# A change to a kernel

A Trainium2 kernel in raw Bass. Each change is traced through the code before it is run; then its result is given, and at the end why.

## The inputs

The reference program's inputs, by name, type and shape:

~~~text
x: float32 [64, 128, 256]
adj: int32 [64, 128, 128]
L0_gnn_ln1_g: float32 [256]
L0_gnn_ln1_b: float32 [256]
L0_gnn_ln2_g: float32 [256]
L0_gnn_ln2_b: float32 [256]
L0_gnn_wq: float32 [256, 256]
L0_gnn_bq: float32 [256]
L0_gnn_wk: float32 [256, 256]
L0_gnn_bk: float32 [256]
L0_gnn_wv: float32 [256, 256]
L0_gnn_bv: float32 [256]
L0_gnn_wo: float32 [256, 256]
L0_gnn_bo: float32 [256]
L0_gnn_w1: float32 [256, 1024]
L0_gnn_b1: float32 [1024]
L0_gnn_w2: float32 [1024, 256]
L0_gnn_b2: float32 [256]
L1_gnn_Wq: float32 [256, 256]
L1_gnn_Wk: float32 [256, 256]
L1_gnn_Wv: float32 [256, 256]
L1_gnn_Wo: float32 [256, 256]
L1_gnn_bo: float32 [256]
L1_gnn_gamma: float32 [256]
L1_gnn_beta: float32 [256]
~~~

## The kernel

This version passes the check below. Parts that the changes do not touch are left out, as marked.

~~~python
import concourse.bass as bass
from concourse import mybir
from contextlib import ExitStack
GRAPHS, NODES, D = 64, 128, 256
HEADS = 8
HD = D // HEADS
HIDDEN = 4 * D
PER = 4
GROUPS = GRAPHS // PER + 1
TOK = PER * NODES
KT = D // 128
HT = HIDDEN // 128
HPT = 128 // HD
# ... lines 14 to 21 left out
def size(g):
    return 2 if isinstance(g, int) and g in (0, GROUPS - 1) else PER
def pairs(g):
    return range(size(g) // 2)
def graph0(g):
    return 0 if isinstance(g, int) and g == 0 else PER * g - 2
def pair0(g):
    return 0 if isinstance(g, int) and g == 0 else 2 * g - 1
def ln0(g):
    return 0 if isinstance(g, int) and g == 0 else 13 * g - 6
def ln_end(g):
    return ln0(g) + 3 * size(g) + 1
def is_last(g):
    return isinstance(g, int) and g == GROUPS - 1
# ... lines 36 to 39 left out
def build(nc, x, adj, ln1_g, ln1_b, ln2_g, ln2_b, wq, bq, wk, bk, wv, bv, wo, bo, w1, b1, w2, b2,
# ... lines 41 to 49 left out
    with ExitStack() as ctx:
        def sb(name, shape, dt=f32):
            return ctx.enter_context(nc.sbuf_tensor(name, shape, dt))
        def sem(name):
            return ctx.enter_context(nc.semaphore(name))
# ... lines 55 to 88 left out
        p_s = sb("p_s", [128, HPT, 4, NODES])
        neg_max = sb("neg_max", [128, HPT, 4])
        psum = sb("psum", [128, HPT, 4])
        rsum = sb("rsum", [128, HPT, 4])
# ... lines 93 to 98 left out
        x2 = sb("x2", [128, PER, D])
# ... lines 100 to 102 left out
        vo = sb("vo", [128, PER, D])
        p1 = sb("p1", [128, PER, NODES])
# ... lines 105 to 114 left out
        def by_blocks(g):
            return not (isinstance(g, int) and g < 2)
# ... lines 117 to 119 left out
        def blocks_done(g, q, r):
            return 4 * (pair0(g) - pair0(2) + q) + r + 1
# ... lines 122 to 134 left out
        l1_T = {"wq1": x1_b2[:, 0:KT, :], "wk1": x1_b2[:, KT:2 * KT, :], "wv1": x2[:, KT:2 * KT, :]}
        bv_cols = x1[:, KT, :].rearrange("p (t n) -> p t n", t=KT)
        lns = {n: dict(stats=sb(f"stats{n}", [128, PER, 6]), mv=sb(f"mv{n}", [128, PER, 2]),
                       ve=sb(f"ve{n}", [128, PER]), rstd=sb(f"rstd{n}", [128, PER])) for n in (1, 2, 3, 4)}
        def ln_of(n, g):
            return lns[4 if n == 3 and is_last(g) else n]
# ... lines 141 to 147 stand in the diff
                            t=(7, 4), s1=5, vo=(6,), p1=7, av1=(6,)),
                       dict(nx=(4, 7), k=(5, 6), q=(5, 4), v=(6, 4), av=(0, 2), wo=(1, 3)),
                       dict(nx=(7, 5), k=(5, 6), q=(5, 6)))
        l1_bank, l1_mm_bank = (4, 6, 5), (7, 4)
        def at(n, g):
            if isinstance(g, int) and g < len(first_banks):
# ... lines 154 to 180 left out
        pe_s, pe_pT, pe_av, pe_wo = sem("pe_s"), sem("pe_pT"), sem("pe_av"), sem("pe_wo")
        pe_n2T = sem("pe_n2T")
        pe_up, pe_down = sem("pe_up"), sem("pe_down")
# ... lines 184 to 187 left out
        act_k, act_q, act_v = sem("act_k"), sem("act_q"), sem("act_v")
        act_p, act_pT = sem("act_p"), sem("act_pT")
        act_attn, act_wo, dve_wo = sem("act_attn"), sem("act_wo"), sem("dve_wo")
        act_n2T = sem("act_n2T")
        act_h, act_h_hi = sem("act_h"), sem("act_h_hi")
        act_x2T, act_x2T_hi = sem("act_x2T"), sem("act_x2T_hi")
        act_t, act_vo = sem("act_t"), sem("act_vo")
        act_p1, act_p1T = sem("act_p1"), sem("act_p1T")
# ... lines 196 to 201 stand in the diff
        dve_n2T = sem("dve_n2T")
        dve_h = sem("dve_h")
        dve_x2 = sem("dve_x2")
        dve_x2T = sem("dve_x2T")
        dve_t, dve_vo = sem("dve_t"), sem("dve_vo")
        dve_s1, dve_r1 = sem("dve_s1"), sem("dve_r1")
# ... lines 208 to 222 left out
        def _(sp):
            def load_x(g):
                if not (isinstance(g, int) and g <= 1):
                    sp.wait_ge(ln_dve[1], ln0(g))
                    sp.wait_ge(pool_xbo, g)
                sp.dma_start(xs[:, 0:size(g), :], group_of(x, "n d", g)).then_inc(x_load, 16)
            def load_adj(g):
                sp.wait_ge(pool_bias, g)
                sp.dma_start(adj_i[:, 0:size(g), :], group_of(adj, "n k", g)).then_inc(adj_load, 16)
# ... lines 232 to 236 left out
            def store_blocks(g, q):
                sp.wait_ge(dve_blocks, blocks_done(g, q, HPT - 1))
                for a in range(NODES // 32):
                    sp.dma_start(parked[q].rearrange("r b j a x -> j (r b) a x")[:, :, a, :],
                                 pT[32 * a:32 * a + 32, :, :, :].rearrange("p r b x -> p (r b) x")).then_inc(park_store[q], 16)
            def load_blocks(g, q):
                for u in pairs(g):
                    sp.wait_ge(park_store[u], 64 * g - 64)
                sp.dma_start(pT_of[q][:, :, :, :].rearrange("p r a x -> p r (a x)"),
                             parked[q].rearrange("r b j a x -> (b j) r (a x)")).then_inc(park_load[q], 16)
            def load_row(dst, src, signal):
                sp.dma_start(dst[:, :], src.rearrange("(a d) -> a d", a=1).to_broadcast([128, D])).then_inc(signal, 16)
# ... lines 249 to 262 left out
            load_adj(1)
            for i in range(2):
                load_weight("w2", w2_raw[i], w2[HIDDEN // 2 * i:HIDDEN // 2 * (i + 1)])
            for dst, src in row_loads:
# ... lines 267 to 291 stand in the diff
                sp.dma_start(out[graph0(GROUPS - 2) + 2 * q:graph0(GROUPS - 2) + 2 * q + 2].rearrange("b n d -> n b d"),
                             y[:, of_pair(q), :]).then_inc(out_store, 16)
            for b in range(2):
                sp.wait_ge(dve_out, PER + b + 1)
                sp.dma_start(out[GRAPHS - 2 + b], home("y", GROUPS - 1)[:, b, :]).then_inc(out_store, 16)
            sp.wait_ge(out_store, 16 * (GROUPS + 2))
        @block.tensor
        def _(pe):
# ... lines 300 to 352 left out
            def l1_transpose(i):
                pe.wait_ge(w_load["l1"], L1_ALL)
                pe.wait_ge(*((dve_nxT, 4), (act_k, 4), (dve_h, 4))[i])
# ... lines 356 to 372 left out
                    last.then_inc(pe_l1_mm, 1)
            def norm_transpose(g):
                if isinstance(g, int) and g == 2:
# ... lines 376 to 382 stand in the diff
                    last.then_inc(pe_nxT, 1)
            def project_k(g, m):
                if isinstance(g, int) and g <= 2:
# ... lines 386 to 406 left out
            def project_v(g, q):
                if q == 0:
                    pe.wait_ge(dve_nxT, 2 * g + 2)
                if isinstance(g, int) and g == 1:
                    pe.wait_ge(*((act_l1, 2), (dve_h, 3))[q])
                elif isinstance(g, int) and g == 2 and q == 1:
                    pe.wait_ge(act_p1T, 1)
                elif not (isinstance(g, int) and g < 3):
                    pe.wait_ge(*((dve_x1, pair0(g) - 1), (dve_vo, g - 2))[q])
                for b in (2 * q, 2 * q + 1):
                    for t in range(KT):
                        last = mm3(bank[at("v", g)[q]][:, row(b)], both(nxT, ALL, t, nodes(b)), both(wv_p, ALL, t),
                                   t == 0, t == KT - 1)
                last.then_inc(pe_v, 1)
            def scores(g, q):
                if q == 0:
                    pe.wait_ge(act_k, 2 * g + 2)
# ... lines 424 to 430 stand in the diff
                    pe.wait_ge(dve_x1, pair0(g))
                else:
                    pe.wait_ge(act_pT, 2 * pair0(g) + 2)
                    pe.wait_ge(dve_pT, 2 * pair0(g) + 2)
                for place in range(4):
                    b, t = 2 * q + place // 2, place % 2
                    for r in range(HPT):
                        part = slice(HD * r, HD * r + HD)
# ... lines 439 to 441 left out
            def p_transpose(g, q):
                for r in range(HPT):
                    pe.wait_ge(dve_p, 4 * (pair0(g) + q) + r + 1)
                    for place in range(4):
                        last = tr(bank[r][:, nodes(place)], p_s[:, r, place, :], ident[:, :])
                    last.then_inc(pe_pT, 1)
# ... lines 448 to 453 stand in the diff
                pe.wait_ge(act_v, pair0(g) + q + 1)
                for place in range(4):
                    b, t = 2 * q + place // 2, place % 2
                    for r in range(HPT):
                        last = mm(bank[at("av", g)[q]][HD * r:HD * r + HD, nodes(place)], v[:, b, HPT * t + r, :],
                                  pT_part(g, q, r, place), start=True, stop=True, tile_position=(0, HD * r))
                last.then_inc(pe_av, 1)
            def out_project(g, q):
                if isinstance(g, int) and g == 0:
                    pe.wait_ge(dve_wo, 1)
                pe.wait_ge(dve_attn, pair0(g) + q + 1)
                for b in range(2):
                    for t in range(KT):
                        last = mm3(bank[at("wo", g)[q]][:, row(b)], both(avT_of[q], ALL, 2 * b + t), both(wo_p, ALL, t),
                                   t == 0, t == KT - 1)
                last.then_inc(pe_wo, 1)
            def n2_transpose(g, B):
# ... lines 471 to 478 stand in the diff
                        last = tr(bank[at("n2", g)[t]][:, nodes(b)], nx[:, b, 128 * t:128 * t + 128], ident[:, :])
                    last.then_inc(pe_n2T, 1)
            def mlp_up(g, j, A):
                if j == 0:
                    pe.wait_ge(dve_n2T, 2 * g + 2)
                if is_last(g):
                    if j >= 4:
                        pe.wait_ge(dve_h, HT * g + j - 3)
# ... lines 487 to 491 left out
                elif j == 2:
                    pe.wait_ge(dve_y, graph0(g) - 2 if not isinstance(g, int) or g > 1 else graph0(g))
# ... lines 494 to 497 left out
                elif j >= 4:
                    pe.wait_ge(dve_h, HT * g + j - 3)
# ... lines 500 to 503 left out
            def mlp_down(g, q, graphs=(0, 1)):
                if q == 0 and graphs[0] == 0:
                    pe.wait_ge(dve_h, HT * g + (7 if isinstance(g, int) and g == 0 else 5))
                for b in [2 * q + i for i in graphs]:
                    for i in range(HT):
                        j = hidden(g, i)
                        if b == 0:
                            pe.wait_ge(dve_h, HT * g + i + 1)
                        last = mm3(bank[at("down", g)[q]][:, row(b)], both(hT, ALL, j, nodes(b)), both(w2_p, ALL, j),
                                   i == 0, i == HT - 1)
                if graphs[-1] == 1:
                    last.then_inc(pe_down, 1)
            def last_down(g, b, tiles):
                if b == 0 and tiles[0] == 0:
                    pe.wait_ge(dve_h, HT * g + 5)
                for j in tiles:
                    if b == 0:
                        pe.wait_ge(dve_h, HT * g + j + 1)
# ... lines 522 to 525 left out
            def x2_transpose(g):
                pe.wait_ge(dve_x2, pair0(g) + (size(g) if is_last(g) else size(g) // 2))
                if isinstance(g, int) and g == 0:
                    pe.wait_ge(dve_lo, SPLIT["vo1"])
                for t in range(KT):
                    for b in range(size(g)):
                        last = tr(bank[at("x2", g)[t]][:, nodes(b)], home("x2", g)[:, b, 128 * t:128 * t + 128], ident[:, :])
# ... lines 533 to 547 stand in the diff
                    for t in range(KT):
                        last = mm(bank[at("s1", g)][:, nodes(b)], home("tT", g)[:, t, nodes(b)], home("x2T_f", g)[:, t, nodes(b)],
                                  start=(t == 0), stop=(t == KT - 1))
                last.then_inc(pe_s1, 1)
            def vo_project(g, q, P):
                if isinstance(g, int) and g == 0:
# ... lines 554 to 561 stand in the diff
                                   t == 0, t == KT - 1)
                last.then_inc(pe_vo, 1)
            def p1_transpose(g):
                pe.wait_ge(act_p1, graph0(g) + size(g))
                if isinstance(g, int) and g == GROUPS - 2:
# ... lines 567 to 587 left out
            def turn(gp, ga, gb):
# ... lines 589 to 592 left out
                mlp_up(gb, 7, True)
                project_k(gp, 0)
# ... lines 595 to 614 stand in the diff
                if size(gp) > 2:
                    project_v(gp, 1)
# ... lines 617 to 622 left out
            def first_turn():
# ... lines 624 to 631 left out
                pe.wait_ge(dve_x1, 2)
# ... lines 633 to 648 left out
                out_project(1, 1)
                project_q(2, 1)
# ... lines 651 to 663 stand in the diff
                mlp_up(gb, 4, True)
                attend(ga, 0)
                mlp_up(gb, 5, True)
                mlp_up(gb, 6, True)
                out_project(ga, 0)
# ... lines 669 to 671 left out
                mlp_down(gb, 1)
                for j in range(4):
                    mlp_up(ga, j, False)
                x2_transpose(gb)
                for j in range(4, HT):
# ... lines 677 to 683 stand in the diff
                last_down(ga, 1, range(2, HT))
                pe.wait_ge(dve_vo, gb)
                attend1(gb, 0)
                x2_transpose(ga)
                vo_project(gb, 1, False)
# ... lines 689 to 695 stand in the diff
                attend1(ga, 0)
            pe.wait_ge(pool_ident, 2)
# ... lines 698 to 739 left out
        def _(act):
            run = nc.scalar.activation
# ... lines 742 to 760 left out
            def layer1_high(k):
                w, scale = ((qk1_p, SCALE1), (vo1_p, 1.0))[k]
                act.wait_ge(pe_l1_mm, 1 + k)
                run(w[0][:, :, :], bank[l1_mm_bank[k]][:, :].rearrange("p (m d) -> p m d", m=KT), ACT.Copy,
                    scale=scale).then_inc(act_hi, 1)
            def l1_copy(i, n):
                act.wait_ge(pe_l1, 1 + i)
                run(l1_T[n], bank[l1_bank[i]][:, :].rearrange("p (c d) -> p c d", c=KT), ACT.Identity).then_inc(act_l1, 1)
# ... lines 769 to 772 left out
            def k_copy(g, t):
# ... lines 774 to 778 left out
                run(kT[:, t, toks(g)], bank[at("k", g)[t]][:, toks(g)], ACT.Identity, bias=cols["bk"][:, t:t + 1]).then_inc(act_k, 1)
            def q_copy(g, t):
                act.wait_ge(pe_q, 2 * g + t + 1)
                run(qT[:, t, toks(g)], bank[at("q", g)[t]][:, toks(g)], ACT.Identity, bias=cols["bq"][:, t:t + 1]).then_inc(act_q, 1)
            def v_copy(g, q):
                act.wait_ge(pe_v, pair0(g) + q + 1)
                act.wait_ge(pe_av, pair0(g) - 1 if q == 0 and not (isinstance(g, int) and g < 2) else pair0(g))
                identity(v[:, of_pair(q), :, :],
# ... lines 787 to 794 stand in the diff
                act.wait_ge(pe_pT, 4 * (pair0(g) + q) + r + 1)
                run(pT_of[q][:, r, :, :], bank[r][:, :].rearrange("p (h n) -> p h n", h=4), ACT.Identity).then_inc(act_pT, 1)
            def high_wo():
                act.wait_ge(w_load["wo"], 16)
                run(wo_p[0][:, :, :], raw["wo"], ACT.Copy).then_inc(act_wo, 1)
            def attn_high(g, q):
                act.wait_ge(pe_av, pair0(g) + q + 1)
                act.wait_ge(pe_wo, pair0(g))
                identity(avT_of[q][0], bank[at("av", g)[q]][:, :].rearrange("p (h n) -> p h n", h=4)).then_inc(act_attn, 1)
            def n2T_copy(g):
                for t in range(KT):
                    act.wait_ge(pe_n2T, 2 * g + t + 1)
                    identity(n2T[0][:, t, toks(g)], bank[at("n2", g)[t]][:, toks(g)]).then_inc(act_n2T, 1)
            def gelu(g, i):
                j = hidden(g, i)
                if isinstance(g, int) and g == 0:
                    act.wait_ge(pe_up, 2 * (j // 2) + 2)
                    if j % 2:
                        act.wait_ge(dve_h, i - 1)
                else:
                    act.wait_ge(pe_up, HT * g + j + 1)
                h = up_place(g, j)
                run(h, h, ACT.Gelu, bias=cols["b1"][:, j:j + 1]).then_inc(act_h, 1)
                act.wait_ge(act_h, HT * g + i + 1)
                act.wait_ge(pe_down, pair0(g))
                identity(hT[0][:, j, toks(g)], h).then_inc(act_h_hi, 1)
            def x2T_copy(g):
                for t in range(KT):
                    act.wait_ge(pe_x2T, 2 * g + t + 1)
                    identity(home("x2T_f", g)[:, t, toks(g)], bank[at("x2", g)[t]][:, toks(g)]).then_inc(act_x2T, 1)
# ... lines 825 to 828 left out
            def last_x2T(g):
                for t in range(KT):
                    act.wait_ge(pe_x2T, 2 * g + t + 1)
                    identity(home("x2T", g)[0][:, t, toks(g)], bank[at("x2", g)[t]][:, toks(g)]).then_inc(act_x2T_hi, 1)
                for t in range(KT):
                    act.wait_ge(dve_x2T, 2 * g + t + 1)
                    identity(home("x2T_f", g)[:, t, toks(g)], bank[at("x2", g)[t]][:, toks(g)]).then_inc(act_x2T, 1)
            def t_copy(g):
                act.wait_ge(pe_t, 2 * g + 1)
                run(home("tT", g)[:, 0, toks(g)], bank[at("t", g)[0]][:, toks(g)], ACT.Identity).then_inc(act_t, 1)
            def exps1(g):
                act.wait_ge(dve_s1, g + 1)
# ... lines 841 to 845 left out
            def vo_copy(g, q=0):
                act.wait_ge(pe_vo, pair0(g) + q + 1)
                run(home("vo", g)[:, of_pair(q), :], bank[at("vo", g)[q]][:, :].rearrange("p (b d) -> p b d", b=2), ACT.Identity).then_inc(act_vo, 1)
# ... lines 849 to 852 left out
            def turn(gp, ga, gb):
                whole = size(gp) > 2
# ... lines 855 to 858 left out
                for j in range(5, HT):
                    gelu(gb, j)
                k_copy(gp, 0)
                k_copy(gp, 1)
                run(probe[:, :], minus_half[:, 0:1], ACT.Exp)
# ... lines 864 to 887 stand in the diff
                    v_copy(gp, 1)
            def first_turn():
                run(probe[:, :], minus_half[:, 0:1], ACT.Gelu)
# ... lines 891 to 914 left out
                q_copy(2, 1)
                t_copy(0)
# ... lines 917 to 930 stand in the diff
                gelu(gb, 1)
                for j in range(2, 5):
                    gelu(gb, j)
                attn_high(ga, 0)
                for j in range(5, HT):
# ... lines 936 to 998 left out
        def _(dve):
            V = nc.vector
# ... lines 1001 to 1045 left out
            def l1_low(k, n, w, scale):
                dve.wait_ge(act_hi, SPLIT[n])
                low(w[1][:, :, :], bank[l1_mm_bank[k]][:, :].rearrange("p (m d) -> p m d", m=KT), w[0][:, :, :],
                    scale).then_inc(dve_lo, 1)
            def sums(n, g, src, graphs):
                for b in graphs:
                    V.bn_stats(ln_of(n, g)["stats"][:, b, :], src[:, b, :]).then_inc(ln_dve[n], 1)
            def moments(n, g):
# ... lines 1054 to 1056 left out
                for b in range(k):
                    V.bn_aggr(t["mv"][:, b, :], t["stats"][:, b, :]).then_inc(s, 1)
                dve.wait_ge(s, ln0(g) + 2 * k)
                dve.wait_ge(ln_pool[n], g)
                V.tensor_scalar(t["ve"][:, 0:k], t["mv"][:, 0:k, 1], EPS, None, ALU.add).then_inc(s, 1)
            def normed(n, g, src, dst):
# ... lines 1063 to 1065 left out
                for b in range(size(g)):
                    V.tensor_scalar(dst[:, b, :], src[:, b, :], t["mv"][:, b, 0:1], t["rstd"][:, b:b + 1],
                                    ALU.subtract, ALU.mult).then_inc(s, 1)
# ... lines 1069 to 1076 left out
            def norm1(g):
                if not (isinstance(g, int) and g < 2):
                    dve.wait_ge(pe_n2T, 2 * g - 2)
                normed(1, g, x_of(g), nx)
            def nxT_low(g):
                for t in range(KT):
                    dve.wait_ge(act_nxT, 2 * g + t + 1)
                    low(nxT[1][:, t, toks(g)], bank[at("nx", g)[t]][:, toks(g)], nxT[0][:, t, toks(g)]).then_inc(dve_nxT, 1)
            def biased(g, q, r):
# ... lines 1086 to 1109 stand in the diff
                    else:
                        dve.wait_ge(park_store[0], 64 * g - 64)
                V.transpose(pT[:, r, :, :].rearrange("p b (l i) -> p l b i", l=4),
                            p_s[:, r, :, :].rearrange("p l (b j) -> p l b j", j=32)).then_inc(dve_blocks, 1)
            def pT_copy(g, q, r):
                dve.wait_ge(pe_pT, 4 * (pair0(g) + q) + r + 1)
                V.tensor_copy(pT_of[q][:, r, :, :], bank[r][:, :].rearrange("p (h n) -> p h n", h=4)).then_inc(dve_pT, 1)
# ... lines 1117 to 1119 left out
            def attn_low(g, q):
                dve.wait_ge(act_attn, pair0(g) + q + 1)
                low(avT_of[q][1], bank[at("av", g)[q]][:, :].rearrange("p (h n) -> p h n", h=4),
                    avT_of[q][0]).then_inc(dve_attn, 1)
            def residual1(g, q, B):
# ... lines 1125 to 1129 left out
                V.tensor_tensor(x1[:, of_pair(q), :], bank[at("wo", g)[q]][:, :].rearrange("p (b d) -> p b d", b=2),
                                x_bo[:, of_pair(q), :], ALU.add).then_inc(dve_x1, 1)
            def sums2(g, q):
                dve.wait_ge(dve_x1, pair0(g) + q + 1)
# ... lines 1134 to 1137 left out
            def n2T_low(g):
                for t in range(KT):
                    dve.wait_ge(act_n2T, 2 * g + t + 1)
                    low(n2T[1][:, t, toks(g)], bank[at("n2", g)[t]][:, toks(g)], n2T[0][:, t, toks(g)]).then_inc(dve_n2T, 1)
            def h_low(g, i):
                j = hidden(g, i)
                dve.wait_ge(act_h_hi, HT * g + i + 1)
                low(hT[1][:, j, toks(g)], up_place(g, j), hT[0][:, j, toks(g)]).then_inc(dve_h, 1)
# ... lines 1146 to 1149 left out
                V.tensor_tensor(home("x2", g)[:, b, :], bank[at("down", g)[b]][:, 0:D], x1_b2[:, b, :], ALU.add).then_inc(dve_x2, 1)
            def residual2(g, q):
                dve.wait_ge(pe_down, pair0(g) + q + 1)
                if q == 0:
                    dve.wait_ge(pool_x1b, g + 1)
                    dve.wait_ge(dve_y, graph0(g))
                V.tensor_tensor(home("x2", g)[:, of_pair(q), :], bank[at("down", g)[q]][:, :].rearrange("p (b d) -> p b d", b=2),
                                x1_b2[:, of_pair(q), :], ALU.add).then_inc(dve_x2, 1)
            def x2T_low(g):
                for t in range(KT):
                    dve.wait_ge(act_x2T_hi, 2 * g + t + 1)
                    x_p = home("x2T", g)
                    low(x_p[1][:, t, toks(g)], bank[at("x2", g)[t]][:, toks(g)], x_p[0][:, t, toks(g)]).then_inc(dve_x2T, 1)
# ... lines 1163 to 1170 left out
                    last = V.tensor_tensor_reduce(home("p1", g)[:, b, :], bank[at("s1", g)][:, NODES * b:NODES * b + NODES],
                                                  pen1[:, b, :], -1.0, -3.0 * MASKED, ALU.add, ALU.min, neg_max1[:, b:b + 1])
                last.then_inc(dve_s1, 1)
            def vo_copy(g, q=1):
                dve.wait_ge(pe_vo, pair0(g) + q + 1)
                V.tensor_copy(vo[:, of_pair(q), :], bank[at("vo", g)[q]][:, :].rearrange("p (b d) -> p b d", b=2)).then_inc(dve_vo, 1)
# ... lines 1177 to 1179 left out
            def residual3(g, q):
# ... lines 1181 to 1187 left out
                for b in (2 * q, 2 * q + 1):
                    if is_last(g):
                        dve.wait_ge(pe_av1, pair0(g) + b + 1)
                    V.scalar_tensor_tensor(out=home("y", g)[:, b, :], in0=av1_place(g, b),
                                           scalar=rsum1[:, b:b + 1], in1=home("x2", g)[:, b, :],
                                           op0=ALU.mult, op1=ALU.add).then_inc(dve_y, 1)
# ... lines 1194 to 1199 left out
            def end_sums(u):
# ... lines 1201 to 1203 left out
                for b in (2 * q, 2 * q + 1):
                    V.bn_stats(ln_of(3, g)["stats"][:, b, :], home("y", g)[:, b, :]).then_inc(end_dve, 1)
            def end_moments(u):
# ... lines 1207 to 1209 left out
                dve.wait_ge(ln_pool[3], GROUPS - 2)
                dve.sem_inc(stand_dve, 1)
                for b in (2 * q, 2 * q + 1):
                    V.bn_aggr(t["mv"][:, b, :], t["stats"][:, b, :]).then_inc(end_dve, 1)
                dve.wait_ge(end_dve, 7 * u + 4)
                V.tensor_scalar(t["ve"][:, of_pair(q)], t["mv"][:, of_pair(q), 1], EPS, None, ALU.add).then_inc(end_dve, 1)
            def end_gained(u):
# ... lines 1217 to 1219 left out
                for b in (2 * q, 2 * q + 1):
                    V.scalar_tensor_tensor(out=o[:, b, :], in0=o[:, b, :], scalar=t["mv"][:, b, 0:1], in1=rows["gamma"][:, :],
                                           op0=ALU.subtract, op1=ALU.mult).then_inc(end_dve, 1)
            def end_shifted(u):
# ... lines 1224 to 1227 left out
                for b in (2 * q, 2 * q + 1):
                    V.scalar_tensor_tensor(out=o[:, b, :], in0=o[:, b, :], scalar=t["rstd"][:, b:b + 1], in1=rows["beta"][:, :],
                                           op0=ALU.mult, op1=ALU.add).then_inc(dve_out, 1)
            def turn(gp, ga, gb, gc):
                whole = size(gp) > 2
# ... lines 1233 to 1294 stand in the diff
                divided(1, 0, 2)
                l1_low(0, "qk1", qk1_p, SCALE1)
                divided(1, 0, 3)
# ... lines 1298 to 1330 left out
                biased(2, 0, 0)
                biased(2, 0, 1)
                norm2(1)
                biased1(0)
                biased(2, 0, 2)
                biased(2, 0, 3)
# ... lines 1337 to 1349 stand in the diff
                h_low(gb, 0)
                moments(3, gc)
                h_low(gb, 1)
                h_low(gb, 2)
                attn_low(ga, 0)
# ... lines 1355 to 1449 left out
        def _(pool):
            P = nc.gpsimd
# ... lines 1452 to 1457 left out
            def rstd(n, g):
                k = size(g)
                pool.wait_ge(ln_dve[n], ln0(g) + 2 * k + 1)
                t = ln_of(n, g)
                P.tensor_tensor(t["rstd"][:, 0:k], t["ve"][:, 0:k], minus_half[:, 0:k], ALU.pow).then_inc(ln_pool[n], 1)
# ... lines 1463 to 1466 left out
                P.tensor_tensor(t["rstd"][:, of_pair(q)], t["ve"][:, of_pair(q)], minus_half[:, of_pair(q)], ALU.pow).then_inc(end_pool, 1)
            def adjacency(g):
                k = size(g)
                pool.wait_ge(adj_load, 16 * g + 16)
                pool.wait_ge(pool_adj_f, g)
                pool.sem_inc(stand_pool, 1)
                P.tensor_copy(adj_g[:, 0:k, :], adj_i[:, 0:k, :]).then_inc(pool_adj, 1)
                pool.wait_ge(pool_adj, g + 1)
                pool.sem_inc(stand_pool, 1)
                P.tensor_scalar(pen0[:, 0:k, :], adj_g[:, 0:k, :], 0.0, MASKED, ALU.is_le, ALU.mult).then_inc(pool_pen0, 1)
            def edges(g):
                k = size(g)
                pool.wait_ge(pool_adj, g + 1)
                pool.wait_ge(pool_bias, g)
                pool.sem_inc(stand_pool, 1)
                P.tensor_scalar(adj_s[:, 0:k, :], adj_g[:, 0:k, :], 0.1, None, ALU.mult).then_inc(pool_edge, 1)
                pool.wait_ge(pool_edge, 2 * g + 1)
                P.tensor_tensor(adj_s[:, 0:k, :], adj_s[:, 0:k, :], adj_g[:, 0:k, :], ALU.mult).then_inc(pool_edge, 1)
            def bias(g):
                k = size(g)
                pool.wait_ge(dve_s, 4 * pair0(g))
                pool.wait_ge(pool_pen0, g + 1)
                pool.wait_ge(pool_edge, 2 * g + 2)
                P.tensor_tensor(bias0[:, 0:k, :], adj_s[:, 0:k, :], pen0[:, 0:k, :], ALU.add).then_inc(pool_bias, 1)
            def mask1(g):
                k = size(g)
                pool.wait_ge(dve_s1, g)
                pool.wait_ge(pool_adj_f, g + 1)
                pool.sem_inc(stand_pool, 1)
                P.tensor_scalar(pen1[:, 0:k, :], adj_f[:, 0:k, :], 0.0, MASKED, ALU.is_equal, ALU.mult).then_inc(pool_pen1, 1)
            def move_up(g):
                k = size(g)
                pool.wait_ge(pool_adj, g + 1)
                pool.wait_ge(pool_pen1, g)
                pool.sem_inc(stand_pool, 1)
                P.tensor_copy(adj_f[:, 0:k, :], adj_g[:, 0:k, :]).then_inc(pool_adj_f, 1)
            def first_x_plus_bo():
                pool.wait_ge(ln_dve[1], ln_end(0))
                pool.wait_ge(dve_shift, 7)
                P.tensor_tensor(x_bo[:, 0:2, :], x_bo[:, 0:2, :], row_of("bo", 2), ALU.add).then_inc(pool_xbo, 1)
            def x_plus_bo(g):
                k = size(g)
                pool.wait_ge(x_load, 16 * g)
                pool.wait_ge(dve_x1, pair0(g))
                P.tensor_tensor(x_bo[:, 0:k, :], xs[:, 0:k, :], row_of("bo", k), ALU.add).then_inc(pool_xbo, 1)
            def x1_plus_b2(g):
                k = size(g)
                pool.wait_ge(dve_x1, pair0(g) + k // 2)
                if isinstance(g, int) and g == 0:
                    pool.wait_ge(row_load, ROWS_ALL)
                    pool.wait_ge(pe_l1_mm, 1)
                else:
                    pool.wait_ge(dve_x2, pair0(g))
                P.tensor_tensor(x1_b2[:, 0:k, :], x1[:, 0:k, :], row_of("b2", k), ALU.add).then_inc(pool_x1b, 1)
            def x2_plus_bo(g):
                k = size(g)
                pool.wait_ge(pe_x2T, 2 * g + 2)
                x = home("x2", g)
                P.tensor_tensor(x[:, 0:k, :], x[:, 0:k, :], row_of("bo1", k), ALU.add).then_inc(pool_x2b, 1)
            def gain(g, graphs):
                pool.wait_ge(ln_dve[3], ln_end(g) - size(g) + graphs)
                o = home("y", g)
                P.tensor_tensor(o[:, 0:graphs, :], o[:, 0:graphs, :], row_of("gamma", graphs), ALU.mult).then_inc(pool_out, 1)
            def offset(g, graphs):
# ... lines 1531 to 1551 stand in the diff
            def last_turn(ga, gb, gc):
                rstd(3, gc)
                pool.wait_ge(ln_dve[3], ln_end(gc))
                gain(gc, size(gc))
                offset(gc, size(gc))
                rstd(2, ga)
                pool.wait_ge(ln_dve[2], ln_end(ga))
# ... lines 1559 to 1570 left out
            pool.wait_ge(ln_dve[1], ln_end(1))
            first_x_plus_bo()
            adjacency(1)
            edges(1)
            bias(1)
            rstd(2, 0)
            pool.wait_ge(ln_dve[2], ln_end(0))
            x_plus_bo(1)
# ... lines 1579 to 1585 stand in the diff
            turn(GROUPS - 1, GROUPS - 2, GROUPS - 3, GROUPS - 4)
            last_turn(GROUPS - 1, GROUPS - 2, GROUPS - 3)
# ... lines 1588 to 1606 left out
~~~

## The check

Each version is built for the chip and then run in the instruction-level simulator with its race detector on. The run must end, and the outputs must be finite and agree with the reference within bounds. A version can fail by a data race, a semaphore race, a deadlock, NaN or inf, wrong values, a read of memory that it has not written, or a refusal by the build. The simulator fills memory that was never written with NaN and refuses most reads of bytes that still belong to an earlier tile.

## Change 1, to the kernel above

~~~diff
--- before.py
+++ after.py
@@ -141,7 +141,7 @@
         bank = [ctx.enter_context(nc.psum_tensor(f"bank{i}", [128, 512], f32)) for i in range(8)]
         up_bank = (4, 5, 6, 7)
         usual_banks = dict(nx=(0, 1), k=(2, 3), q=(0, 1), v=(6, 7), av=(6, 7), wo=(6, 7), up=up_bank, down=(4, 5),
-                           n2=(4, 5), x2=(4, 5), t=(4, 5), s1=7, vo=(6, 7), p1=6, av1=(6, 7))
+                           n2=(4, 5), x2=(4, 5), t=(4, 5), s1=5, vo=(6, 7), p1=6, av1=(6, 7))
         own_banks = dict(nx=(0, 1), k=(2, 3), q=(0, 1), v=(6,), av=(0,), wo=(1,), up=(0, 1, 2, 3), down=(0, 1),
                          n2=(2, 3), x2=(2, 3), t=(4, 5), s1=1, vo=(0,), p1=3, av1=(2, 1))
         first_banks = (dict(nx=(6, 7), k=(5, 6), q=(5, 4), v=(6,), av=(0,), wo=(1,), n2=(4, 5), down=(6,), x2=(7, 4),
@@ -196,6 +196,7 @@
         ln_dve = {n: sem(f"ln{n}_dve") for n in (1, 2, 3)}
         dve_nxT = sem("dve_nxT")
         dve_s, dve_r, dve_p = sem("dve_s"), sem("dve_r"), sem("dve_p")
+        pool_p = sem("pool_p")
         dve_blocks = sem("dve_blocks")
         park_store, park_load = [sem(f"park_store{q}") for q in range(2)], [sem(f"park_load{q}") for q in range(2)]
         dve_pT, dve_attn, dve_x1 = sem("dve_pT"), sem("dve_attn"), sem("dve_x1")
@@ -267,25 +268,27 @@
                 load_row(dst, src, row_load)
             load_adj(2)
             load_x(2)
+            load_adj(3)
             store_blocks(2, 0)
-            load_adj(3)
             load_x(3)
-            def turn(gp, ga, gc):
-                store_blocks(ga, 1)
-                load_blocks(ga, 0)
-                load_blocks(ga, 1)
+            store_blocks(2, 1)
+            for q in range(2):
+                load_blocks(2, q)
+            def turn(gp, gc):
                 if not is_last(gp):
                     load_adj(gp + 1)
                 store(gc)
                 store_blocks(gp, 0)
                 if not is_last(gp):
                     load_x(gp + 1)
-            turn(3, 2, 0)
+                    store_blocks(gp, 1)
+                for q in pairs(gp):
+                    load_blocks(gp, q)
+            turn(3, 0)
             with sp.Fori(3, GROUPS - 3) as g:
-                turn(g + 1, g, g - 2)
-            turn(GROUPS - 2, GROUPS - 3, GROUPS - 5)
-            turn(GROUPS - 1, GROUPS - 2, GROUPS - 4)
-            load_blocks(GROUPS - 1, 0)
+                turn(g + 1, g - 2)
+            turn(GROUPS - 2, GROUPS - 5)
+            turn(GROUPS - 1, GROUPS - 4)
             store(GROUPS - 3)
             for q in range(2):
                 sp.wait_ge(dve_out, 2 * q + 2)
@@ -376,7 +379,7 @@
                     pe.wait_ge(dve_l1, 1)
                 pe.wait_ge(ln_dve[1], ln_end(g))
                 if not (isinstance(g, int) and g < 3):
-                    pe.wait_ge(dve_p, 4 * pair0(g))
+                    pe.wait_ge(act_p, 4 * pair0(g))
                 for t in range(KT):
                     for b in range(size(g)):
                         last = tr(bank[at("nx", g)[t]][:, nodes(b)], nx[:, b, 128 * t:128 * t + 128], ident[:, :])
@@ -424,7 +427,7 @@
                     pe.wait_ge(act_q, 2 * g + 2)
                 if by_blocks(g):
                     if q == 1:
-                        pe.wait_ge(dve_p, 4 * pair0(g) + 4)
+                        pe.wait_ge(act_p, 4 * pair0(g) + 4)
                     elif isinstance(g, int) and g == 2:
                         pe.wait_ge(dve_x1, pair0(g))
                 elif q == 0:
@@ -448,6 +451,8 @@
             def attend(g, q):
                 if by_blocks(g):
                     pe.wait_ge(park_load[q], 16 * g - 16)
+                    if not is_last(g):
+                        pe.wait_ge(dve_h, HT * g - HT + 7 + q)
                 else:
                     pe.wait_ge(act_pT, 2 * (pair0(g) + q) + 2)
                     pe.wait_ge(dve_pT, 2 * (pair0(g) + q) + 2)
@@ -471,8 +476,7 @@
                 if B:
                     pe.wait_ge(act_t, g)
                     pe.wait_ge(dve_t, g)
-                    if isinstance(g, int) and g == 1:
-                        pe.wait_ge(dve_s1, g)
+                    pe.wait_ge(dve_s1, g)
                 pe.wait_ge(ln_dve[2], ln_end(g))
                 for t in range(KT):
                     for b in range(size(g)):
@@ -533,15 +537,15 @@
                     last.then_inc(pe_x2T, 1)
             def t_project(g):
                 pe.wait_ge(dve_x2T, 2 * g + 2)
+                if is_last(g):
+                    pe.wait_ge(dve_s1, g)
                 for m in range(KT):
                     for t in range(KT):
                         last = mm3(bank[at("t", g)[m]][:, toks(g)], both(qk1_p, ALL, t, nodes(m)),
                                    both(home("x2T", g), ALL, t, toks(g)),
                                    t == 0, t == KT - 1)
                     last.then_inc(pe_t, 1)
-            def scores1(g, A):
-                if A:
-                    pe.wait_ge(dve_x1, pair0(g + 1) + size(g + 1) // 2)
+            def scores1(g):
                 pe.wait_ge(act_t, g + 1)
                 pe.wait_ge(dve_t, g + 1)
                 for b in range(size(g)):
@@ -554,8 +558,8 @@
                     pe.wait_ge(dve_lo, SPLIT["vo1"])
                 if P and q == 0:
                     pe.wait_ge(act_v, pair0(g + 2) + 1)
-                if q == 1:
-                    pe.wait_ge(dve_s1, g + 1)
+                if P and q == 1:
+                    pe.wait_ge(dve_x1, pair0(g + 1) + size(g + 1) // 2)
                 for b in (2 * q, 2 * q + 1):
                     for t in range(KT):
                         last = mm3(bank[at("vo", g)[q]][:, row(b)], both(home("x2T", g), ALL, t, nodes(b)), both(vo1_p, ALL, t),
@@ -595,20 +599,21 @@
                 project_k(gp, 1)
                 project_q(gp, 0)
                 project_q(gp, 1)
-                mlp_down(gb, 0)
-                scores(gp, 0)
                 attend(ga, 0)
                 attend(ga, 1)
-                mlp_down(gb, 1)
+                scores(gp, 0)
+                mlp_down(gb, 0)
+                mlp_down(gb, 1, (0,))
                 if size(gp) > 2:
                     scores(gp, 1)
+                mlp_down(gb, 1, (1,))
+                out_project(ga, 0)
                 x2_transpose(gb)
-                out_project(ga, 0)
                 out_project(ga, 1)
+                project_v(gp, 0)
                 t_project(gb)
-                project_v(gp, 0)
-                scores1(gb, True)
                 vo_project(gb, 0, True)
+                scores1(gb)
                 vo_project(gb, 1, True)
                 n2_transpose(ga, True)
                 p1_transpose(gb)
@@ -651,13 +656,13 @@
                 t_project(0)
                 scores(2, 0)
                 pe.wait_ge(act_q, 6)
-                scores1(0, False)
+                scores1(0)
                 vo_project(0, 0, False)
                 n2_transpose(1, True)
                 p1_transpose(0)
+                scores(2, 1)
                 project_v(2, 1)
                 attend1_pairs(0)
-                scores(2, 1)
             def last_turn(ga, gb):
                 for j in range(4):
                     mlp_up(gb, j, True)
@@ -677,7 +682,7 @@
                     mlp_up(ga, j, False)
                 t_project(gb)
                 vo_project(gb, 0, False)
-                scores1(gb, False)
+                scores1(gb)
                 last_down(ga, 0, range(0, HT))
                 last_down(ga, 1, range(0, 2))
                 p1_transpose(gb)
@@ -689,7 +694,7 @@
                 t_project(ga)
                 pe.wait_ge(act_vo, gb + 1)
                 attend1(gb, 1)
-                scores1(ga, False)
+                scores1(ga)
                 vo_project(ga, 0, False)
                 p1_transpose(ga)
                 pe.wait_ge(act_vo, ga + 1)
@@ -787,8 +792,15 @@
                          bank[at("v", g)[q]][:, :].rearrange("p (b h d) -> p b h d", b=2, h=HEADS)).then_inc(act_v, 1)
             def exps(g, q, r):
                 act.wait_ge(dve_s, 4 * (pair0(g) + q) + r + 1)
+                if by_blocks(g):
+                    if q == 1:
+                        act.wait_ge(dve_blocks, blocks_done(g, 0, r))
+                    elif r == 0:
+                        act.wait_ge(pe_av, pair0(g))
                 for place in range(4):
-                    last = run(bank[r][:, NODES * place:NODES * place + NODES], p_s[:, r, place, :], ACT.Exp, scale=-1.0,
+                    scored, part = bank[r][:, NODES * place:NODES * place + NODES], p_s[:, r, place, :]
+                    to, of = (part, scored) if by_blocks(g) else (scored, part)
+                    last = run(to, of, ACT.Exp, scale=-1.0,
                                bias=neg_max[:, r, place:place + 1], accum_out=psum[:, r, place:place + 1])
                 last.then_inc(act_p, 1)
             def pT_copy(g, q, r):
@@ -864,24 +876,21 @@
                 q_copy(gp, 0)
                 q_copy(gp, 1)
                 attn_high(ga, 0)
-                exps(gp, 0, 0)
-                exps(gp, 0, 1)
-                exps(gp, 0, 2)
-                exps(gp, 0, 3)
                 attn_high(ga, 1)
+                for r in range(HPT):
+                    exps(gp, 0, r)
+                if whole:
+                    exps(gp, 1, 0)
+                    exps(gp, 1, 1)
+                    exps(gp, 1, 2)
                 x2T_copy(gb)
                 x2T_high(gb)
                 if whole:
-                    exps(gp, 1, 0)
-                    exps(gp, 1, 1)
+                    exps(gp, 1, 3)
+                v_copy(gp, 0)
                 t_copy(gb)
-                if whole:
-                    exps(gp, 1, 2)
-                v_copy(gp, 0)
-                if whole:
-                    exps(gp, 1, 3)
+                vo_copy(gb)
                 exps1(gb)
-                vo_copy(gb)
                 n2T_copy(ga)
                 p1T_copy(gb)
                 if whole:
@@ -917,14 +926,16 @@
                 exps(2, 0, 0)
                 exps(2, 0, 1)
                 exps1(0)
+                exps(2, 0, 2)
+                exps(2, 0, 3)
                 vo_copy(0)
                 n2T_copy(1)
-                exps(2, 0, 2)
                 p1T_copy(0)
+                exps(2, 1, 0)
+                exps(2, 1, 1)
                 v_copy(2, 1)
-                exps(2, 0, 3)
-                for r in range(HPT):
-                    exps(2, 1, r)
+                exps(2, 1, 2)
+                exps(2, 1, 3)
             def last_turn(ga, gb):
                 run(probe[:, :], minus_half[:, 0:1], ACT.Gelu)
                 gelu(gb, 0)
@@ -1086,24 +1097,26 @@
                 dve.wait_ge(pe_s, pair0(g) + q + 1)
                 if q == 0 and r == 0:
                     dve.wait_ge(pool_bias, g + 1)
-                    dve.wait_ge(pe_av, pair0(g))
-                if q == 1 and by_blocks(g):
-                    dve.wait_ge(dve_blocks, blocks_done(g, 0, r))
+                    if not by_blocks(g):
+                        dve.wait_ge(pe_av, pair0(g))
                 dve.sem_inc(stand_dve, 1)
                 for place in range(4):
+                    scored = bank[r][:, NODES * place:NODES * place + NODES]
                     last = V.tensor_tensor_reduce(
-                        p_s[:, r, place, :], bank[r][:, NODES * place:NODES * place + NODES],
+                        scored if by_blocks(g) else p_s[:, r, place, :], scored,
                         bias0[:, 2 * q + place // 2, :], -1.0, -3.0 * MASKED, ALU.add, ALU.min, neg_max[:, r, place:place + 1])
                 last.then_inc(dve_s, 1)
+            def inverse(g, q, r):
+                dve.wait_ge(act_p, 4 * (pair0(g) + q) + r + 1)
+                V.reciprocal(rsum[:, r, :], psum[:, r, :]).then_inc(dve_r, 1)
             def divided(g, q, r):
                 count = 4 * (pair0(g) + q) + r + 1
-                dve.wait_ge(act_p, count)
-                V.reciprocal(rsum[:, r, :], psum[:, r, :]).then_inc(dve_r, 1)
+                inverse(g, q, r)
                 dve.wait_ge(dve_r, count)
                 V.tensor_tensor(p_s[:, r, :, :], bank[r][:, :].rearrange("p (h n) -> p h n", h=4),
                                 rsum[:, r, :, None].to_broadcast([128, 4, NODES]), ALU.mult).then_inc(dve_p, 1)
             def blocks(g, q, r):
-                dve.wait_ge(dve_p, 4 * (pair0(g) + q) + r + 1)
+                dve.wait_ge(pool_p, blocks_done(g, q, r))
                 if r == 0:
                     if q == 0:
                         dve.wait_ge(pe_av, pair0(g) - 1)
@@ -1233,62 +1246,60 @@
                 sums1(gp)
                 moments(1, gp)
                 h_low(gb, 0)
+                norm1(gp)
+                for j in range(1, 5):
+                    h_low(gb, j)
                 sums3(gc)
-                norm1(gp)
-                h_low(gb, 1)
-                h_low(gb, 2)
+                nxT_low(gp)
                 moments(3, gc)
-                h_low(gb, 3)
+                h_low(gb, 5)
+                h_low(gb, 6)
+                h_low(gb, 7)
                 norm3(gc)
-                h_low(gb, 4)
-                nxT_low(gp)
-                for j in range(5, HT):
-                    h_low(gb, j)
+                attn_low(ga, 0)
+                attn_low(ga, 1)
                 for r in range(HPT):
                     biased(gp, 0, r)
-                attn_low(ga, 0)
-                divided(gp, 0, 0)
+                inverse(gp, 0, 0)
+                inverse(gp, 0, 1)
+                inverse(gp, 0, 2)
                 blocks(gp, 0, 0)
-                divided(gp, 0, 1)
+                inverse(gp, 0, 3)
+                residual2(gb, 0)
                 blocks(gp, 0, 1)
-                residual2(gb, 0)
-                divided(gp, 0, 2)
-                divided(gp, 0, 3)
-                attn_low(ga, 1)
                 blocks(gp, 0, 2)
-                residual2(gb, 1)
                 blocks(gp, 0, 3)
                 if whole:
                     biased(gp, 1, 0)
                     biased(gp, 1, 1)
-                x2T_low(gb)
+                    biased(gp, 1, 2)
+                residual2(gb, 1)
+                if whole:
+                    biased(gp, 1, 3)
+                    inverse(gp, 1, 0)
+                    inverse(gp, 1, 1)
                 residual1(ga, 0, True)
                 if whole:
-                    biased(gp, 1, 2)
+                    inverse(gp, 1, 2)
+                    blocks(gp, 1, 0)
+                x2T_low(gb)
                 residual1(ga, 1, True)
                 if whole:
-                    biased(gp, 1, 3)
+                    inverse(gp, 1, 3)
+                    blocks(gp, 1, 1)
                 sums2(ga, 0)
                 sums2(ga, 1)
+                if whole:
+                    blocks(gp, 1, 2)
                 moments(2, ga)
                 t_copy(gb)
                 if whole:
-                    divided(gp, 1, 0)
-                    blocks(gp, 1, 0)
+                    blocks(gp, 1, 3)
                 norm2(ga)
                 biased1(gb)
-                if whole:
-                    divided(gp, 1, 1)
-                    blocks(gp, 1, 1)
                 vo_copy(gb)
-                if whole:
-                    divided(gp, 1, 2)
-                    blocks(gp, 1, 2)
                 n2T_low(ga)
                 inverse_sums1(gb)
-                if whole:
-                    divided(gp, 1, 3)
-                    blocks(gp, 1, 3)
                 residual3(gb, 0)
                 residual3(gb, 1)
             def first_turn():
@@ -1337,13 +1348,17 @@
                 n2T_low(1)
                 inverse_sums1(0)
                 for r in range(HPT):
-                    divided(2, 0, r)
-                    blocks(2, 0, r)
+                    inverse(2, 0, r)
+                blocks(2, 0, 0)
+                blocks(2, 0, 1)
+                for r in range(HPT):
+                    biased(2, 1, r)
+                blocks(2, 0, 2)
+                blocks(2, 0, 3)
                 residual3(0, 0)
                 for r in range(HPT):
-                    biased(2, 1, r)
+                    inverse(2, 1, r)
                 for r in range(HPT):
-                    divided(2, 1, r)
                     blocks(2, 1, r)
             def last_turn(ga, gb, gc):
                 sums3(gc)
@@ -1531,21 +1546,42 @@
                 pool.wait_ge(pool_out, 2 * g + 1)
                 o = home("y", g)
                 P.tensor_tensor(o[:, 0:graphs, :], o[:, 0:graphs, :], row_of("beta", graphs), ALU.add).then_inc(pool_out, 1)
+            def normal(g, q, r):
+                pool.wait_ge(dve_r, 4 * (pair0(g) + q) + r + 1)
+                P.tensor_tensor(p_s[:, r, :, :], p_s[:, r, :, :], rsum[:, r, :, None].to_broadcast([128, 4, NODES]),
+                                ALU.mult).then_inc(pool_p, 1)
+            def first_turn():
+                rstd(1, 2)
+                pool.wait_ge(ln_dve[1], ln_end(2))
+                adjacency(2)
+                edges(2)
+                bias(2)
+                x2_plus_bo(0)
+                rstd(2, 1)
+                pool.wait_ge(ln_dve[2], ln_end(1))
+                x_plus_bo(2)
+                for r in range(HPT):
+                    normal(2, 0, r)
+                for r in range(HPT):
+                    normal(2, 1, r)
+                x1_plus_b2(1)
+                mask1(1)
+                move_up(2)
             def turn(gp, ga, gb, gc):
                 rstd(1, gp)
                 pool.wait_ge(ln_dve[1], ln_end(gp))
-                if gc is not None:
-                    rstd(3, gc)
                 adjacency(gp)
                 edges(gp)
                 bias(gp)
-                if gc is not None:
-                    gain(gc, size(gc))
-                    offset(gc, size(gc))
-                x2_plus_bo(gb)
+                rstd(3, gc)
+                gain(gc, size(gc))
+                offset(gc, size(gc))
+                for q in pairs(gp):
+                    for r in range(HPT):
+                        normal(gp, q, r)
                 x_plus_bo(gp)
                 rstd(2, ga)
-                pool.wait_ge(ln_dve[2], ln_end(ga))
+                x2_plus_bo(gb)
                 x1_plus_b2(ga)
                 mask1(ga)
                 move_up(gp)
@@ -1579,7 +1615,7 @@
             mask1(0)
             move_up(1)
             x1_plus_b2(0)
-            turn(2, 1, 0, None)
+            first_turn()
             turn(3, 2, 1, 0)
             with pool.Fori(3, GROUPS - 2) as g:
                 turn(g + 1, g, g - 1, g - 2)
~~~

### Trace

1. Hunks in order.
   - `s1` moves from bank 7 to bank 5.
   - New semaphore `pool_p`.
   - SP order: `store_blocks(gp, 1)` and `load_blocks` move to the end of the turn.
   - `norm_transpose` and `scores` wait on `act_p` in place of `dve_p`.
   - `attend` gains a `dve_h` wait, and `n2_transpose` waits on `dve_s1` for every g under `if B:`.
   - `t_project` of the last group waits on `dve_s1`; `scores1` drops its `dve_x1` wait; `vo_project` swaps `dve_s1` for `dve_x1`.
   - PE `turn` and `first_turn` are reordered.
   - `exps` reads the bank and writes `p_s` for g >= 2, with new waits; ACT turns are reordered.
   - `biased` writes PSUM in place; `inverse` is split out; `blocks` waits on `pool_p`; DVE turns are reordered.
   - Pool gains `normal` and `first_turn`, its turn is reordered, and `pool.wait_ge(ln_dve[2], ln_end(ga))` goes.

2. Does the `pool_p` count agree? `normal` increments once per (g, q, r) from g=2. `blocks` waits for `blocks_done` = 4*(pair0(g)-pair0(2)+q)+r+1. pair0(2)=3, so (2,0,0) waits 1, (2,1,3) waits 8, and (3,0,0) with pair0=5 waits 9. Pool issues first_turn q=0 then q=1, later `for q in pairs(gp)`; the last group has one pair. The counts agree.

3. Is `p_s` ordered in its new life? ACT writes it (`act_p`), and `inverse` waits on `act_p`, then raises `dve_r`. `normal` waits `dve_r` 4*(pair0+q)+r+1, and `blocks` waits `pool_p`. For q=1, ACT overwrites only after `dve_blocks` blocks_done(g,0,r), so the transpose has read it. For q=0, r=0 waits `pe_av` >= pair0(g). That means attend(g-1,1) is done, which waited `park_load[1]`, hence both stores, hence blocks(g-1,1,3). Rows r=1..3 follow on ACT. At g=2 the value is 3: attends of groups 0 and 1, whose `act_pT`/`dve_pT` waits follow the PE transposes of `p_s`. Closed.

4. Are `psum`, `rsum` and `neg_max` safe? `psum[r]` is rewritten by exps(g,1,r) after dve_blocks(g,0,r), which follows `dve_r`. `rsum[r]` is rewritten by inverse(g,1,r) after that exps, so after `pool_p`. `neg_max[r]` is rewritten by biased(g,1,r) after `pe_s`, and scores(g,1) waits `act_p` 4*pair0(g)+4. Each closes.

5. Banks 0 to 3. `biased` writes `scored` in place, fp32, with one PSUM input, which the Trainium skill allows VectorE. ACT reads after `dve_s`, so DVE and ACT do not meet on a bank. Outside the last group, the next PE writer is scores(g,1), held by `act_p`, or norm_transpose(g+1), held by `act_p` 4*pair0(g+1) (g=2: 20, all exps of group 2). For g=2, scores(2,0) waits `dve_x1` 3, after the wo reads of banks 1 and 3. The hidden lines of `project_k` cannot be checked for another `dve_p` wait.

6. `attend` moved ahead of mlp_down. Bank 6 held hidden tile 6 and bank 7 tile 7 of gb=ga-1. The wait is HT*g-HT+7+q: for ga=2, 15 and 16, which are h_low(1,6) and h_low(1,7). DVE issues all h_low before attn_low, so this does not stall. For the last group the av bank is 0, read through the `park_load` chain. Closed for an identity `hidden` order, whose definition is left out.

7. `s1` on bank 5. t banks are 4 and 5; scores1 waits `act_t` and `dve_t` g+1. n2_transpose(ga) reuses 4 and 5 and waits `dve_s1` >= ga = gb+1, so biased1(gb) has read. In last_turn t_project(ga) waits `dve_s1` GROUPS-1, which is biased1(gb). Group 0 keeps its own bank 5. Group 1 has no `s1` entry in its first dict.

8. Banks 6 and 7 in the turn. out_project(ga,0) waits `dve_attn`. project_v(gp,0) waits `dve_x1` pair0(gp)-1, the read by residual1(ga,0). vo_project(gb,0) waits `act_v` pair0(gb+2)+1. vo_project(gb,1) on bank 7 waits `dve_x1` pair0(ga)+2, residual1(ga,1). In last_turn P is False, so bank 7 has no wait. Its last user is mlp_up(gb,7), read before dve_h 8g+8, which mlp_down waits for at b==0. That answers it.

9. mlp_down(gb,1) split: b=2 runs whole, then scores(gp,1), then b=3. Only the second call increments `pe_down`. Bank 5 accumulation of b=2 is finished before b=3 starts, so clearing the bank's written-bits costs nothing. One increment per q remains.

10. Is there a cycle in a middle turn? PE reaches scores(gp,1) needing exps(gp,0,*). Those need attend(ga,*), already issued, and biased(gp,0,*), after attn_low. DVE residual2(gb,0) needs mlp_down(gb,0), which PE issues before that wait. exps(gp,1,0..2) need blocks(gp,0,0..2), which need Pool normals. Pool reaches them after bias, rstd(3), gain and offset, all fed by earlier DVE work (moments(3), norm3 precede biased). exps(gp,1,3) follows x2T_high; biased(gp,1,3) follows residual2(gb,1), which needs b=3 of mlp_down, free by then. x2T_low precedes inverse(gp,1,3) and needs only x2T_high. No ring.

11. SP against Pool: load_x(gp+1) waits `pool_xbo` gp+1, and x_plus_bo(gp) now follows all normals. Those need inverse(gp,1,3), behind blocks(gp,1,0), which waits `park_store[0]` 64*g-64. SP issues store_blocks(gp,0) before load_x, so it arrives. x_plus_bo also waits residual1(ga,1), on DVE before inverse(gp,1,3). Then store_blocks(gp,1) and the loads run, and next turn's attend finds `park_load` 16*ga-16. The last group skips q=1 and loads one pair.

12. First turn: Pool's x_plus_bo(2) comes before normals, so load_x(3) passes. ACT issues exps(2,0,2..3) before vo_copy(0); biased(2,0,3) comes after biased1(0), fed by scores1(0). scores(2,1) now precedes project_v(2,1), and ACT's exps(2,1,0..1) precede v_copy(2,1); consistent. blocks(2,0,*) need Pool, which waits norm2(1), earlier on DVE.

13. The removed `ln_dve[2]` wait: x1_plus_b2 reads `x1` after `dve_x1` and writes `x1_b2` after `dve_x2` pair0(g). rstd(2) next turn waits ln0(g)+2k+1, past norm2(ga). Nothing there relied on it. `normal` touches SBUF only, legal for GpSimd.

14. Weighing: no fault follows from the printed lines. The riskiest new access is ACT writing `p_s` while Pool and DVE still use it, closed by `act.wait_ge(dve_blocks, blocks_done(g, 0, r))` and the `pe_av` wait. What remains is the left-out waits (`project_k`, `mlp_up`, aliases of `pT_of`). The forecast is a pass.

Verdict before the run: it passes the check (chance of passing: 80 in 100).

### Result

The version passed the check. It also gave the right result on a Trainium2 chip.

## Why change 1 passed

A near version failed with a data race:

~~~text
PsumBankConflict: PSUM bank conflict (core 0): PE WRITE(bank6) and the earlier Activation READ(bank6) both use PSUM bank 6, partitions 0-31, and nothing orders them: the earlier instruction is Activation instruction #180 and engine PE is only synchronized with Activation instructions through #176.
Prior Instruction I-2941 : ACT Activation wait:S[pe_down]>=1 out=[dt.float32r@hT_hi_set+3072:[[4096, 128], [1, 512]]] in=[dt.float32@bank6_set:[[512, 128], [1, 512]], 0, 1, 0] func=ActivationFunctionType.Identity  update:S[act_h_hi]++1
[cut]
~~~

From that version to this one:

~~~diff
--- before.py
+++ after.py
@@ -452,4 +452,6 @@
                 if by_blocks(g):
                     pe.wait_ge(park_load[q], 16 * g - 16)
+                    if not is_last(g):
+                        pe.wait_ge(dve_h, HT * g - HT + 7 + q)
                 else:
                     pe.wait_ge(act_pT, 2 * (pair0(g) + q) + 2)
~~~

The easiest place to break is `attend(ga, 0)` and `attend(ga, 1)`, now issued before `mlp_down(gb, 0)`. Outside the last group they write banks 6 and 7 in turn, which by `up_bank` also hold the last hidden tiles of the group before.

In the kernel before the change, `mlp_down(gb, 0)` came first. Its `pe.wait_ge(dve_h, HT * g + i + 1)` ran to `HT * g + 8`, so every tile had been read. The move takes that cover away.

`pe.wait_ge(dve_h, HT * g - HT + 7 + q)` restores it. For group 2 it waits for 15, then 16. `h_low` increments `dve_h` only after waiting for `act_h_hi`, so both the ACT and the DVE reads are over.

The near version differs only by this wait. Its message names an ACT Identity that waits for `pe_down` >= 1, which is `pair0(1)`, and writes at 3072 = 6 * 512: tile 6 of group 1, read from bank 6. The PE write to partitions 0-31 is not named; it is likely `attend(2, 0)` at r = 0. ACT was known only through #176, and the read is #180.

The deciding rule is in the Trainium skill's PSUM page, and the message agrees: two engines on one bank and quadrant must be ordered. The last group is exempt because its `av` bank is 0. The near version on a chip: not run.

The trace in hindsight. The forecast was right. Step 6 decided it: it found banks 6 and 7 still holding tiles 6 and 7, and recounted the waits as 15 and 16. It named the `h_low` increments but not the ACT read that the near message shows; `act_h_hi` joins the two.

Step 6 assumed an identity order for `hidden`, which is left out; the message shows tile 6 in bank 6, and the pass supports the count. Step 5 left `project_k` open and step 14 the left-out waits and aliases of `pT_of`; the passing run found no fault there. Step 14 ranked `p_s` as the riskiest access, though the near failure lay in the place step 6 treated.

To carry over. When a matmul is moved ahead of another on the PE queue, list the waits that the overtaken instructions performed, and check that every engine still reading the PSUM banks it writes is covered by a wait that PE still performs before it, directly or through another engine's wait.
